# A change to a kernel

A Trainium2 kernel in Tile. Each change is traced through the code before it is run; then its result is given, and at the end why.

## The inputs

From the reference program:

~~~python
kernel_name = 'mk_metaformer_d2_conv_nchw128_0a6681'
~~~

The reference program's inputs, by name, type and shape:

~~~text
x: float32 [2, 128, 64, 64]
L0_conv_b1_offw: float32 [2, 128, 1, 1]
L0_conv_b1_offb: float32 [2]
L0_conv_b1_modw: float32 [1, 128, 1, 1]
L0_conv_b1_modb: float32 [1]
L0_conv_b1_regw: float32 [256, 128, 1, 1]
L0_conv_b1_gng: float32 [256]
L0_conv_b1_gnb: float32 [256]
L0_conv_b2_offw: float32 [2, 128, 1, 1]
L0_conv_b2_offb: float32 [2]
L0_conv_b2_modw: float32 [1, 128, 1, 1]
L0_conv_b2_modb: float32 [1]
L0_conv_b2_regw: float32 [256, 128, 1, 1]
L0_conv_b2_gng: float32 [256]
L0_conv_b2_gnb: float32 [256]
L0_conv_b3_offw: float32 [18, 128, 3, 3]
L0_conv_b3_offb: float32 [18]
L0_conv_b3_modw: float32 [9, 128, 3, 3]
L0_conv_b3_modb: float32 [9]
L0_conv_b3_regw: float32 [256, 128, 3, 3]
L0_conv_b3_gng: float32 [256]
L0_conv_b3_gnb: float32 [256]
L0_conv_b4_offw: float32 [98, 128, 7, 7]
L0_conv_b4_offb: float32 [98]
L0_conv_b4_modw: float32 [49, 128, 7, 7]
L0_conv_b4_modb: float32 [49]
L0_conv_b4_regw: float32 [256, 128, 7, 7]
L0_conv_b4_gng: float32 [256]
L0_conv_b4_gnb: float32 [256]
L0_conv_pool_w: float32 [256, 128, 1, 1]
L0_conv_pool_gng: float32 [256]
L0_conv_pool_gnb: float32 [256]
L0_conv_fuse_w: float32 [128, 1280, 1, 1]
L0_conv_fuse_gng: float32 [128]
L0_conv_fuse_gnb: float32 [128]
L0_ffn_router_w: float32 [128, 8]
L0_ffn_router_b: float32 [8]
L0_ffn_expert_w: float32 [8, 128, 128]
L0_ffn_expert_b: float32 [8, 128]
L1_conv_in_proj_w: float32 [512, 128]
L1_conv_dwconv_w: float32 [512, 1, 5, 5]
L1_conv_conv1d_w: float32 [256, 1, 4]
L1_conv_conv1d_b: float32 [256]
L1_conv_x_proj_w: float32 [40, 256]
L1_conv_dt_proj_w: float32 [256, 8]
L1_conv_dt_proj_b: float32 [256]
L1_conv_A_log: float32 [256, 16]
L1_conv_D: float32 [256]
L1_conv_out_proj_w: float32 [128, 256]
L1_conv_ca_fc1_w: float32 [16, 256]
L1_conv_ca_fc2_w: float32 [256, 16]
L1_conv_sa_conv_w: float32 [1, 2, 7]
L1_ffn_gate_w: float32 [64, 128]
L1_ffn_gate_b: float32 [64]
L1_ffn_weight1: float32 [64, 129, 512]
L1_ffn_weight2: float32 [64, 513, 128]
~~~

## The kernel

This version passes the check below. Parts that the changes do not touch are left out, as marked.

~~~python
import functools
from collections import deque
from contextlib import ExitStack
from itertools import chain
import concourse.bass as bass
import concourse.tile as tile
from concourse import mybir
from concourse._compat import with_exitstack
F32 = mybir.dt.float32
I32 = mybir.dt.int32
AF = mybir.ActivationFunctionType
ALU = mybir.AluOpType
AX = mybir.AxisListType
PSUM = bass.MemoryType.PSUM
ET = mybir.EngineType
DRAM = bass.MemoryType.DRAM
P = 128
B = 2
C = 128
H = W = 64
N = H * W
NT = N // P
GT = 4
# ... lines 24 to 28 left out
BRANCH = [(1, 0), (1, 0), (3, 1), (7, 3)]
TAPS = [(j, ky, kx, p) for j, (k, p) in enumerate(BRANCH) for ky in range(k) for kx in range(k)]
NTAP = len(TAPS)
FIRST = [0, 1, 2, 11]
NO = 3 * NTAP
# ... lines 34 to 36 left out
HID = 512
DS = 16
LC = 512
# ... lines 40 to 55 left out
class Env:
    def __init__(self, tc, ctx, d):
        self.tc, self.nc, self.d = tc, tc.nc, d
        cp = ctx.enter_context(tc.tile_pool(name="const", bufs=1))
        nc = self.nc
        self.ident = cp.tile([P, P], F32, name="ident")
        nc.sync.dma_start(out=self.ident, in_=d["c_ident"])
        self.gm16 = cp.tile([P, P], F32, name="gm16")
        nc.scalar.dma_start(out=self.gm16, in_=d["c_gm16"])
        self.gm8 = cp.tile([P, P], F32, name="gm8")
        nc.scalar.dma_start(out=self.gm8, in_=d["c_gm8"])
        self.zero = cp.tile([P, 512], F32, name="zero")
        nc.vector.memset(self.zero, 0.0)
# ... lines 69 to 74 left out
def token_norm_gen(env, pool, tag, src, dst, eps, act=False):
# ... lines 76 to 83 left out
    if act:
# ... lines 85 to 87 left out
        for j in range(GT):
            nc.scalar.activation(
                dst[:, j, :], src[:, j, :], AF.Identity, bias=nb[:, j : j + 1], scale=rs[:, j : j + 1]
# ... lines 91 to 100 left out
def transpose4(nc, ident, ps, srcs):
    for j, s in enumerate(srcs):
        nc.tensor.transpose(ps[:, j, :], s, ident)
def group_coefs_gen(env, pool, pp, mv, gamma, beta, gm, k, eps, tag):
# ... lines 105 to 107 left out
    ps = pp.tile([P, 2, k], F32, name=tag + "_ps", tag="m")
    nc.vector.tensor_copy(m, mv[:, :, 0])
    nc.tensor.matmul(ps[:, 0, :], gm, m, start=True, stop=True)
    for _ in range(4):
        yield
    nc.vector.tensor_copy(mg, ps[:, 0, :])
    nc.vector.tensor_tensor(d, m, mg, ALU.subtract)
    nc.vector.tensor_tensor(d, d, d, ALU.mult)
    nc.vector.tensor_tensor(d, d, mv[:, :, 1], ALU.add)
    nc.tensor.matmul(ps[:, 1, :], gm, d, start=True, stop=True)
    for _ in range(4):
        yield
    nc.vector.tensor_copy(v, ps[:, 1, :])
    yield from rstd_gen(nc, v, v, eps)
    yield
    nc.vector.tensor_tensor(sc, v, gamma, ALU.mult)
# ... lines 124 to 129 stand in the diff
    def add(self, *gens):
        self.todo.extend(gens)
    def step(self):
        while self.todo:
            try:
                return next(self.todo[0]) or SMALL
            except StopIteration:
                self.todo.popleft()
# ... lines 138 to 141 left out
def mixed(gens, n):
    todo, live = deque(gens), deque()
    while todo or live:
        if todo and len(live) < n:
            live.append(todo.popleft())
        gen = live.popleft()
        try:
            weight = next(gen)
            live.append(gen)
# ... lines 151 to 153 left out
def paced(gens, every, most, units):
    todo, live, last, since = deque(gens), deque(), None, every
    while todo or live:
        if todo and (since >= every or not live) and len(live) < most:
            last, since = todo.popleft(), 0
            live.append(last)
        n, gen = len(live), live.popleft()
        since += gen is last
        try:
            next(gen)
            live.append(gen)
# ... lines 165 to 170 left out
class L0Conv:
    def __init__(self, env, ctx):
        tc, nc, d = env.tc, env.nc, env.d
        self.env = env
        pool = lambda name, bufs, **kw: ctx.enter_context(tc.tile_pool(name=name, bufs=bufs, **kw))
        wp = pool("l0w", 1)
        self.dp = pool("l0d", 1, space=DRAM)
        self.gn = wp.tile([P, 2, 10], F32, name="gn")
        self.gnf = wp.tile([P, 2], F32, name="gnf")
        self.stats = [wp.tile([P, 8, NG, 6], F32, name=f"stats{b}") for b in range(B)]
        self.xm = [wp.tile([P, 1], F32, name=f"xm{b}") for b in range(B)]
        self.table = [self.dp.tile([TW * TW, 4 * C], F32, name=f"table{b}", tag=f"table{b}") for b in range(B)]
        self.yd = [self.dp.tile([8, P, N], F32, name=f"yd{b}", tag=f"yd{b}") for b in range(B)]
        self.xp = [self.dp.tile([P, H + 6, W + 6], F32, name=f"xp{b}", tag=f"xp{b}") for b in range(B)]
        self.fd = [self.dp.tile([P, N], F32, name=f"fd{b}", tag=f"fd{b}") for b in range(B)]
        dram = lambda name, shape, dt: self.dp.tile(shape, dt, name=name, tag=name)
        self.w4d = {(1, g): dram(f"w4d{g}", [P, GT, NTAP, 4], F32) for g in range(NG)}
        self.idxd = {(1, g): dram(f"idxd{g}", [P, GT, NTAP], I32) for g in range(NG)}
        self.normed = set()
# ... lines 190 to 201 left out
        self.sp = pool("l0n", 1)
# ... lines 203 to 215 left out
        for r, at in ((0, 0), (2, 26)):
# ... lines 217 to 273 left out
        yield from mixed([self.norm_group(b, g, self.sp, pp, tag, slack=2) for g in range(NG)], 2)
        yield from self.norm_end(b)
    def norm_group(self, b, g, sp, pp, tag, xc=None, xn=None, slack=0, put=None):
# ... lines 277 to 279 left out
        if xc is None:
            xc = sp.tile([P, 512], F32, name=f"xc{g % 2}")
            nc.sync.dma_start(out=xc, in_=env.d["x"][b, :, g * 512 : (g + 1) * 512])
            for _ in range(1 + slack):
                yield
        pt = pp.tile([P, GT, P], F32, name="nrm_pt", tag=tag)
        transpose4(nc, env.ident, pt, [xc[:, j * P : (j + 1) * P] for j in range(GT)])
        if xn is None:
            xn = sp.tile([P, GT, C], F32, name=f"xn{g % 2}")
        nc.scalar.copy(xn, pt)
# ... lines 290 to 294 left out
        at = self.padc[g % 2][:, :, 3 : 3 + W]
        nc.scalar.copy(at, pb.rearrange("p j (y x) -> p (j y) x", x=W))
        for dy in range(2):
            for dx in range(2):
                q = 2 * dy + dx
                to = tab[2 - dy : 2 - dy + H, 2 - dx : 2 - dx + W, q * C : (q + 1) * C]
                to = to.rearrange("(t two) x c -> two x t c", two=2)
                for yl in range(2):
# ... lines 303 to 305 left out
                    store() if put is None else put.append(store)
# ... lines 307 to 318 left out
    def offset_stream(self, runs, ahead=None):
# ... lines 320 to 337 left out
        for b, g, dst in runs:
            while not (ahead or b in self.normed):
                yield from piece()
            idx, w4 = dst or self.new_group(self.op)
            stage = ahead or self.rows(b, 8 * g)
# ... lines 343 to 356 left out
            for fill in FILLS:
# ... lines 358 to 369 left out
                todo.append((3 if len(self.p_f) > 1 else 0, fs))
                if len(self.p_f) == 1:
                    yield from piece()
            ahead = None
# ... lines 374 to 408 left out
    def products(self, po, name, wins):
# ... lines 410 to 419 left out
        one = (3, "23")
        taps = [(m, n, u, v) for m, u in enumerate(STREAMS[a]) for n, v in enumerate(STREAMS[b])]
        rank = lambda u, v: (u in MID and v in MID) + (u in one and v in one)
        taps.sort(key=lambda t: -rank(*t[2:]))
        todo = []
        for i, (m, n, u, v) in enumerate(taps):
            r = rank(u, v)
            at = 33 if r == 0 else 6 if r == 1 and i else 0
            todo.append(
# ... lines 429 to 438 left out
    def combine(self, fill, po, run, g, idx, w4, store):
        nc = self.env.nc
        two = lambda ap: ap.unsqueeze(1).to_broadcast([P, 2, NO])
        add = lambda out, x, y: nc.vector.tensor_tensor(out, x, y, ALU.add)
        one = lambda i: po[:, i, :]
# ... lines 444 to 446 left out
        def new(other):
            run["raw"] = self.op.tile([P, OT, NO], F32, name="raw")
            add(run["raw"], run["to"], two(other))
        def first():
            run["to"] = self.op.tile([P, OT, NO], F32, name="to")
            add(run["to"], two(one(0)), two(self.obias))
            add(run["to"][:, 0, :], run["to"][:, 0, :], one(1))
        def second():
            add(run["to"][:, 1, :], run["to"][:, 1, :], one(0))
            new(one(1))
        def third():
            add(run["raw"], run["raw"], po)
            return end(0)
        def fourth():
            new(one(0))
            add(run["raw"][:, 0, :], run["raw"][:, 0, :], one(1))
        def fifth():
            add(run["raw"][:, 1, :], run["raw"][:, 1, :], one(0))
            return end(1)
        return [(first, second, third, fourth, fifth)[FILLS.index(fill)]]
    def corners(self, y0, py, raw, idx, w4, store):
        nc, sp = self.env.nc, self.op
        yxm = sp.tile([P, 3, OT, NTAP], F32, name="yxm")
        for i, (k, _) in enumerate(BRANCH):
            o, n = 3 * FIRST[i], k * k
            for s in range(3):
# ... lines 473 to 479 left out
                else:
                    nc.scalar.activation(dst, src, AF.Sigmoid)
# ... lines 482 to 530 left out
    def run(self, build, after):
        env, tc, nc = self.env, self.env.tc, self.env.nc
        pools = lambda ctx: lambda name, bufs, **kw: ctx.enter_context(tc.tile_pool(name=name, bufs=bufs, **kw))
        with ExitStack() as ctx:
# ... lines 535 to 540 left out
            first = ctx.enter_context(ExitStack())
# ... lines 542 to 545 left out
            right = lambda name: pools(psum)(name, 1, space=PSUM, side="right")
            self.p_f = deque([right("l0po")])
            cur = self.new_group(self.ip)
            with (
                tc.tile_pool(name="nrm", bufs=3) as sp,
                tc.tile_pool(name="nrmp", bufs=4, space=PSUM) as pp,
            ):
                xs = []
# ... lines 554 to 595 left out
            def more():
# ... lines 597 to 599 left out
            conv, rest = Side(), Side()
            self.late, self.made = deque(), [0, 0]
            rest.add(self.norm(1, p_m, "misc"), more(), build)
            ahead = {}
# ... lines 604 to 614 left out
            rest.drain()
            psum.close()
            first.close()
            side = ctx.enter_context(tc.tile_pool(name="l0ps", bufs=2, space=PSUM))
# ... lines 619 to 629 left out
            rest.drain()
# ... lines 631 to 638 left out
    def sample(self, b, g, idx, w4, conv, rest, pace, after):
# ... lines 640 to 656 left out
        for br, (k, _) in enumerate(BRANCH):
            for t in range(FIRST[br], FIRST[br] + k * k):
# ... lines 659 to 673 left out
                pt = self.p_t.tile([P, GT, P], F32, name="pst")
# ... lines 675 to 687 left out
    def product(self, b, g, br, t, st):
        nc = self.env.nc
        self.made[b] += 1
        first, last = t == FIRST[br], t == FIRST[br] + BRANCH[br][0] ** 2 - 1
# ... lines 692 to 711 left out
    def finish(self, b, cp, fp, sp, pp, cs):
        env, nc, d = self.env, self.env.nc, self.env.d
        stats, xm = self.stats[b], self.xm[b]
        ps = lambda shape, name: pp.tile(shape, F32, name=name, tag="m")
# ... lines 716 to 749 left out
                ycs[g] = sp.tile([P, 8, cs], F32, name="yc", bufs=2)
# ... lines 751 to 756 left out
        held = deque()
# ... lines 758 to 797 left out
        for py in range(2):
# ... lines 799 to 804 left out
class L0Ffn:
    def __init__(self, env, wp):
        nc, d = env.nc, env.d
        self.env, self.used = env, 0
        self.rw = wp.tile([P, E0], F32, name="rw")
        self.rb = wp.tile([P, E0], F32, name="rb")
        self.ew = wp.tile([P, E0 * C], F32, name="ew")
        self.eb = wp.tile([E0, C], F32, name="eb")
        self.tri = wp.tile([P, E0, E0], F32, name="tri")
        nc.sync.dma_start(out=self.rw, in_=d["router_w"])
        nc.sync.dma_start(out=self.rb, in_=d["router_b"].partition_broadcast(P))
        nc.sync.dma_start(out=self.ew, in_=d["expert_w"])
        nc.sync.dma_start(out=self.eb, in_=d["expert_b"].rearrange("o (e c) -> (o e) c", c=C))
        nc.sync.dma_start(out=self.tri, in_=d["c_tri"].partition_broadcast(P))
# ... lines 819 to 824 left out
    def group(self, b, g, residual, norm, x2, sp, pp):
        env, nc = self.env, self.env.nc
        bank = lambda shape, name: pp.tile(shape, F32, name=name, tag="m")
# ... lines 828 to 831 left out
        pt = bank([P, GT, P], "pt")
# ... lines 833 to 861 left out
        s1 = sp.tile([P, GT], F32, name="s1")
# ... lines 863 to 885 left out
        nc.vector.reciprocal(s1, s1)
        nc.vector.tensor_tensor(gate, gate, s1.unsqueeze(2).to_broadcast([P, GT, E0]), ALU.mult)
        yield
        yield from self.take()
        pg = bank([E0, GT, P], "pg")
# ... lines 891 to 898 left out
        ws = sp.tile([P, GT, E0, C], F32, name="ws")
        for j in range(GT):
            for h in range(2):
                yield from self.take()
                px = bank([P, half, C], "px")
# ... lines 904 to 906 left out
                to, by = ws[:, j, h * half : (h + 1) * half, :], gate[:, j, h * half : (h + 1) * half]
# ... lines 908 to 916 left out
        po = bank([P, 512], "po")
        nc.tensor.matmul(po, self.eb, gtr, start=True, stop=False)
        for j in range(GT):
            for e in range(E0):
                nc.tensor.matmul(
                    po[:, j * P : (j + 1) * P],
                    ws[:, j, e, :],
# ... lines 924 to 931 left out
        xs = row("xs")
        nc.scalar.copy(xs.rearrange("p j t -> p (j t)"), po)
# ... lines 934 to 936 left out
        pq = bank([P, GT, P], "pq")
        transpose4(nc, env.ident, pq, [xs[:, j, :] for j in range(GT)])
# ... lines 939 to 944 left out
        yield from norm(b, xt, row("hn"), g, sp, bank, self, act)
PH, PW = 8, 6
KP = (PH + 4) * (PW + 4)
NI, NJ = H // PH, (W + PW - 1) // PW
NPATCH = NI * NJ
NPOS = PH * PW
CG = 128
YG = 64
TG = 32
ORDER = [2, 3, 0, 1]
# ... lines 955 to 964 left out
        for at in range(0, NPOS * TG, 512):
# ... lines 966 to 979 left out
class L1Conv:
    def __init__(self, env, dp, wp, x2, x3):
        nc, d = env.nc, env.d
        self.env, self.dp, self.x2, self.x3 = env, dp, x2, x3
        self.pos = dp.tile([512 // TG, KP, NPOS, TG], F32, name="pos")
        self.wp, self.hs = wp, {}
    def constants(self):
        nc, d, wp = self.env.nc, self.env.d, self.wp
        def load(name, shape, src=None):
            t = wp.tile(shape, F32, name="w_" + name)
# ... lines 990 to 992 left out
        self.c1b = load("conv1d_b", [P, 2])
        self.xpw = load("x_proj_w", [P, 2, 40])
        self.dtb = load("dt_proj_b", [P, 2])
        self.A = load("A_log", [P, 2, DS])
# ... lines 997 to 1016 left out
    def borders(self, b, hp):
        nc = self.env.nc
        hs = self.hs[b] = hp.tile([P, NJ, H + 4, PW + 4], F32, name="hs")
        for rest in (hs[:, :, 0:2, :], hs[:, :, H + 2 :, :], hs[:, 0, :, 0:2], hs[:, NJ - 1, :, PW:]):
            nc.vector.memset(rest, 0.0)
        yield
    def convs(self, b, sp, pp):
        env, nc, d = self.env, self.env.nc, self.env.d
        bank = lambda shape, name: pp.tile(shape, F32, name=name, tag="m")
        held = deque()
        def later(*todo):
            held.append(todo)
# ... lines 1029 to 1038 left out
        hs, own, tm, beside = self.hs[b], {}, {}, deque()
        def room():
            while len(held) > 1:
                for f in held.popleft():
                    f()
        halves = [o * CG // TG + q for o in ORDER for q in range(CG // TG)]
# ... lines 1045 to 1049 left out
        def matrices():
            if halves:
                q = halves.pop(0)
# ... lines 1053 to 1067 left out
        for at, o in enumerate(ORDER):
            X = sp.tile([KP, CG, NPATCH], F32, name="X", bufs=1)
            for p0 in range(0, NPATCH, 4):
                ps = bank([KP, 4, CG], "ps1")
                for k in range(4):
                    i, j = divmod(p0 + k, NJ)
                    patch = hs[:, j, PH * i : PH * i + PH + 4, :].rearrange("p y x -> p (y x)")
                    nc.tensor.matmul(ps[:, k, :], patch, own[o], start=True, stop=True)
                later(copy(X[:, :, p0 : p0 + 4], ps.rearrange("p k c -> p c k")))
# ... lines 1077 to 1079 left out
            for part in range(CG // YG):
                Y = sp.tile([NPATCH, NPOS // 2, 2, YG], F32, name="Y", bufs=1)
                YS = Y.rearrange("p s h c -> p h s c")
                ch = part * YG
                for c0 in range(0, YG, 8):
                    ps = bank([NPATCH, 8, NPOS], "ps2")
                    t = tm[(o * CG + ch + c0) // TG]
                    for c in range(8):
                        nc.tensor.matmul(
                            ps[:, c, :], X[:, ch + c0 + c, :], t[:, :, c0 % TG + c], start=True, stop=True
                        )
                    later(copy(YS[:, :, :, c0 : c0 + 8], ps.rearrange("p c (h s) -> p h s c", h=2)))
# ... lines 1092 to 1102 left out
                for py in range(PH // 2):
                    img = sp.tile([P, NI, W], F32, name="img", tag="io", bufs=3)
                    for x0, nx in ((0, 4), (4, 2)):
                        ps = bank([P, nx, NPATCH], "ps3")
                        for x in range(nx):
                            two = Y[:, py * PW + x0 + x, :, :].rearrange("p h c -> p (h c)")
                            nc.tensor.transpose(ps[:, x, :], two, env.ident[:NPATCH, :NPATCH])
                        nj = NJ if x0 + nx <= W - PW * (NJ - 1) else NJ - 1
                        to = view(img, x0, [(W, NI), (PW, nj), (1, nx)])
                        todo = [copy(to, ps.rearrange("p x (i j) -> p i j x", j=NJ)[:, :, 0:nj, :])]
                        if x0:
                            for h in range(2):
                                row = dst[:, py + h * PH // 2, :, :]
                                todo.append(functools.partial(nc.sync.dma_start, out=row, in_=img[h * YG : (h + 1) * YG]))
# ... lines 1117 to 1130 left out
            if at == 1:
                beside.append(self.position_attention(b, zst, sp, bank, room))
            if at == 2:
                beside.append(mixed([self.channel_stats(b, 0, g, st, sp) for g in range(NG)], 2))
        yield from mixed([self.channel_stats(b, 1, g, st, sp) for g in range(NG)], 3)
        yield from self.channel_attention(b, st, sp, bank)
    def norm(self, b, x, hn, g, sp, bank, banks, act):
        env, nc, hs = self.env, self.env.nc, self.hs[b]
# ... lines 1139 to 1141 left out
        pb = bank([P, GT, P], "pb")
# ... lines 1143 to 1146 left out
        nc.scalar.copy(
            hs[:, 1:NJ, rows, 0:PW].rearrange("p j y x -> p y j x"),
            pb[:, :, 4:W].rearrange("p y (j x) -> p y j x", x=PW),
        )
        nc.scalar.copy(hs[:, 0, rows, 2:PW], pb[:, :, 0:4])
        banks.give()
        nc.scalar.copy(hs[:, 0 : NJ - 1, rows, PW : PW + 4], hs[:, 1:NJ, rows, 0:4])
        yield
    def channel_stats(self, b, half, g, st, sp):
        nc = self.env.nc
        xs = sp.tile([P, 512], F32, name="xst", tag="io", bufs=3)
        nc.sync.dma_start(out=xs, in_=self.xsd[b][half * P : (half + 1) * P, g * 512 : (g + 1) * 512])
        for _ in range(3):
            yield
        nc.vector.tensor_reduce(st[:, half, 0, g : g + 1], xs, AX.X, ALU.add)
        nc.vector.tensor_reduce(st[:, half, 1, g : g + 1], xs, AX.X, ALU.max)
        yield
    def channel_attention(self, b, st, sp, bank):
        nc = self.env.nc
        one = lambda shape, name: sp.tile(shape, F32, name=name, bufs=1)
        amp = one([P, 2, 2], "amp")
# ... lines 1168 to 1172 left out
        p1 = bank([16, 2], "p1")
        for half in range(2):
            nc.tensor.matmul(p1, self.fc1[:, half, :], amp[:, half, :], start=half == 0, stop=half == 1)
        r1, r2 = one([16, 2], "r1"), one([16, 2], "r2")
        nc.scalar.activation(r1, p1, AF.Sigmoid)
        nc.vector.tensor_tensor(r2, r1, p1, ALU.mult)
        yield
        p2 = bank([P, 2, 2], "p2")
        for half in range(2):
            nc.tensor.matmul(p2[:, half, :], self.fc2[:, half * P : (half + 1) * P], r2, start=True, stop=True)
        ca = one([P, 2], "ca")
        nc.vector.tensor_reduce(ca, p2, AX.X, ALU.add)
        nc.scalar.activation(ca, ca, AF.Sigmoid)
        nc.vector.tensor_tensor(self.w1[b], self.c1w, ca.unsqueeze(2).to_broadcast([P, 2, 4]), ALU.mult)
        yield
    def position_attention(self, b, zst, sp, bank, room):
        nc = self.env.nc
        zz = sp.tile([NPATCH, 2, NPOS], F32, name="zz", bufs=1)
        for s, op in enumerate((ALU.add, ALU.max)):
            nc.vector.tensor_reduce(zz[:, s, :], zst[:, s, :, :].rearrange("p o s -> p s o"), AX.X, op)
        nc.vector.tensor_scalar(zz[:, 0, :], zz[:, 0, :], 1.0 / 256, None, ALU.mult)
# ... lines 1194 to 1196 left out
        for s in range(2):
            img = att[s, 3 : 3 + N].rearrange("(i y x) -> i y x", y=PH, x=W)
            for i in range(NI):
                src = zz[NJ * i : NJ * (i + 1), s, :].rearrange("p (y x) -> p y x", x=PW)
# ... lines 1201 to 1207 left out
        yield from mixed([self.position_weights(b, g, sp, bank, room) for g in range(NG)], 3)
    def position_weights(self, b, g, sp, bank, room):
# ... lines 1210 to 1218 left out
        room()
        pa = bank([1, 512], "pa")
        nc.tensor.matmul(pa, self.saw, sh, start=True, stop=True)
        row = sp.tile([1, 512], F32, name="row", tag="io", bufs=3)
        nc.scalar.activation(row, pa, AF.Sigmoid)
        nc.sync.dma_start(out=self.sad[b][:, g * 512 : (g + 1) * 512], in_=row)
        yield
    def tap_sums(self, b, xc, xs, zz, sa, wk):
        nc, halves = self.env.nc, range(2)
        tap = [wk("tap0"), wk("tap1")]
        w1 = lambda half, t: self.w1[b][:, half, t : t + 1]
        for h in halves:
            bias = self.c1b[:, h : h + 1]
            nc.scalar.activation(xs[:, h, :], xc[:, h, 0:LC], AF.Identity, scale=w1(h, 0), bias=bias)
            nc.scalar.mul(tap[h][:, 0, :], xc[:, h, 1 : 1 + LC], w1(h, 1))
            yield
        for t in range(2):
            for h in halves:
                nc.gpsimd.tensor_tensor(xs[:, h, :], xs[:, h, :], tap[h][:, t, :], ALU.add)
                if t == 0:
                    nc.scalar.mul(tap[h][:, 1, :], xc[:, h, 2 : 2 + LC], w1(h, 2))
                yield
        for h in halves:
            nc.gpsimd.tensor_tensor(zz[:, h, :], zz[:, h, :], sa, ALU.mult)
            yield
            u = xs[:, h, :]
            nc.vector.scalar_tensor_tensor(u, xc[:, h, 3 : 3 + LC], w1(h, 3), u, ALU.mult, ALU.add)
        yield
        yield
        s1, s2 = wk("sg1"), wk("sg2")
        nc.scalar.activation(s1, xs, AF.Sigmoid)
        nc.scalar.activation(s2, zz, AF.Sigmoid)
        yield
        yield
        for h in halves:
            nc.gpsimd.tensor_tensor(xs[:, h, :], xs[:, h, :], s1[:, h, :], ALU.mult)
            yield
        yield
        self.s2 = s2
# ... lines 1258 to 1285 stand in the diff
        yield
        for h in halves:
            nc.gpsimd.tensor_tensor(xs[:, h, :], xs[:, h, :], s1[:, h, :], ALU.mult)
            yield
        yield
        self.s2 = s2
    def prepare(self, b, k, sp, pp, res):
        env, nc = self.env, self.env.nc
        l0 = k * LC
        bank = lambda shape, name: pp.tile(shape, F32, name=name, tag="m")
        wk = lambda name: sp.tile([P, 2, LC], F32, name=name, tag="wk", bufs=3)
        xc = sp.tile([P, 2, LC + 3], F32, name="xc", bufs=1)
        xsd = self.xsd[b].rearrange("(h p) l -> p h l", p=P)
        if k:
            nc.sync.dma_start(out=xc, in_=xsd[:, :, l0 - 3 : l0 + LC])
        else:
            nc.gpsimd.memset(xc[:, :, 0:3], 0.0)
            nc.sync.dma_start(out=xc[:, :, 3:], in_=xsd[:, :, 0:LC])
# ... lines 1304 to 1315 stand in the diff
        else:
            yield from self.tap_sums(b, xc, xs, zz, sa, wk)
        s2 = self.s2
# ... lines 1319 to 1324 stand in the diff
        bc = self.dp.tile([DS, LC], F32, name=f"bc{b}_{k}", tag=f"bc{b}_{k}")
        nc.sync.dma_start(out=bc, in_=xd[8 : 8 + DS, :])
        res.update(bc=bc)
        yield
        pt = bank([P, GT, 40], "pt")
        for j in range(GT):
            nc.tensor.transpose(pt[:, j, :], xd[:, j * P : (j + 1) * P], env.ident[0:40, 0:40])
        yield
        ct = sp.tile([P, GT, DS], F32, name="ct")
        nc.scalar.copy(ct, pt[:, :, 8 + DS :])
        res.update(ct=ct)
        v = wk("v")
        pd = []
        for h in halves:
            pd.append(bank([P, LC], "pd"))
            nc.tensor.matmul(pd[h], self.dtw[:, h * P : (h + 1) * P], xd[0:8, :], start=True, stop=True)
            nc.gpsimd.tensor_tensor(zz[:, h, :], zz[:, h, :], s2[:, h, :], ALU.mult)
            yield
        for h in halves:
            nc.scalar.activation(v[:, h, :], pd[h], AF.Identity, bias=self.dtb[:, h : h + 1])
            yield
        e, q = wk("e"), wk("q")
        nc.scalar.activation(e, v, AF.Abs)
        nc.scalar.activation(e, e, AF.Exp, scale=-1.0)
        yield from gap(3)
# ... lines 1350 to 1352 left out
        dl = sp.tile([P, 2, LC], F32, name="delta")
        du = sp.tile([P, 2, LC], F32, name="du")
        ts = [dl, du] * 2
        for i, (sc, _, add) in enumerate(SQUARES):
            nc.scalar.activation(ts[i], e, AF.Square, bias=self.sqb[:, i : i + 1], scale=sc)
            yield
            if i:
                nc.vector.scalar_tensor_tensor(q, ts[i - 1], SQUARES[i - 1][2], q, ALU.add, ALU.mult)
        yield
        nc.vector.scalar_tensor_tensor(q, ts[-1], SQUARES[-1][2], q, ALU.add, ALU.mult)
        yield
        nc.vector.scalar_tensor_tensor(dl, v, 0.0, q, ALU.max, ALU.add)
        yield from gap(2)
        for h in halves:
# ... lines 1367 to 1373 stand in the diff
            nc.vector.memset(state, 0.0)
        dg = sp.tile([P, 2, P], F32, name="dg", bufs=1)
        for h in range(2):
            nc.vector.tensor_scalar(dg[:, h, :], env.ident, self.D[:, h : h + 1], None, ALU.mult)
# ... lines 1378 to 1388 stand in the diff
                k, half, n = units[u]
                dbs[u] = sp.tile([P, LC], F32, name="db", bufs=AHEAD + 1)
                nc.gpsimd.tensor_tensor(dbs[u], pieces[k]["du"][:, half, :], rows.pop(u), ALU.mult)
        def decay(u):
            if u < len(units):
                k, half, n = units[u]
                das[u] = ps.tile([P, LC], F32, name="da")
                dl = pieces[k]["dl"][:, half, :]
                nc.scalar.activation(das[u], dl, AF.Exp, scale=self.A[:, half, n : n + 1])
        fetched = 0
        def fetch(u):
            nonlocal fetched
            while fetched <= min(u, len(units) - 1):
                k, half, n = units[fetched]
                if "bc" not in pieces.get(k, {}):
                    break
                rows[fetched] = sp.tile([P, LC], F32, name="bcb", bufs=BCB)
                nc.sync.dma_start(out=rows[fetched], in_=pieces[k]["bc"][n].partition_broadcast(P))
# ... lines 1407 to 1419 stand in the diff
            for j in range(cut, GT):
                nc.scalar.activation(ws[u][:, j, :], ht[:, j, :], AF.Copy, scale=ct[:, j, n : n + 1])
        def add(u):
            k, half, n = units[u]
            if n == 0:
                py[k] = ps.tile([P, LC], F32, name="py", bufs=1)
                nc.tensor.matmul(py[k], dg[:, half, :], pieces[k]["xs"][:, half, :], start=True, stop=False)
            w = ws.pop(u)
            for j in range(GT):
                nc.tensor.matmul(
                    py[k][:, j * P : (j + 1) * P],
                    w[:, j, :],
                    env.ident,
                    is_transpose=True,
                    start=False,
                    stop=n == DS - 1 and j == GT - 1,
                )
        def gate(u):
            k, half, n = units[u]
# ... lines 1439 to 1445 stand in the diff
        fetch(BCB - 3)
        for u in range(AHEAD):
            drive(u)
        decay(0)
        decay(1)
        side, keep, credit = Side(), None, 0
        for u, (k, half, n) in enumerate(units):
            state = states[k // NK]
            if k and half == 0 and n == 5:
                side.todo.appendleft(project(k - 1))
            last = n == DS - 4 and half == 1
            if last and k == NK - 1:
                rest.drain()
            if k + 1 < B * NK and k + 1 not in pieces and (k != NK - 1 or not rest.todo):
                gen, pieces[k + 1] = nxt(k + 1)
                side.add(gen)
# ... lines 1462 to 1468 stand in the diff
            if last:
                side.drain()
                fetch(u + BCB - 2)
            drive(u + AHEAD)
            if keep:
                nc.gpsimd.tensor_copy(*keep)
            keep = state[:, half, n : n + 1], hs[u][:, LC - 1 : LC]
            decay(u + 2)
# ... lines 1477 to 1481 left out
            adds.append((u + (4 if n == 0 else 3), add, u))
            if n == DS - 1:
                adds.append((u + 4, gate, u))
            for _ in range(2 if rest.todo or k != NK - 1 else 4):
                side.step()
            credit += 1
            while credit > 0 and rest.todo:
                credit -= rest.step()
# ... lines 1490 to 1493 left out
        for _ in project(B * NK - 1):
            pass
    def project(self, b, k, ys, sp, pp):
        nc = self.env.nc
        xr = sp.tile([P, 2, LC], F32, name="xr", tag="wk", bufs=3)[:, 0, :].rearrange("p (j c) -> p j c", j=GT)
        nc.sync.dma_start(out=xr, in_=self.x2[b][:, k * GT : (k + 1) * GT, :])
        yield
        po = pp.tile([P, GT, P], F32, name="po", tag="m")
        for j in range(GT):
            for half in range(2):
                nc.tensor.matmul(
                    po[:, j, :],
                    ys[:, half, j * P : (j + 1) * P],
                    self.ow[:, half, :],
                    start=half == 0,
                    stop=half == 1,
                )
        yield
        yield
        yield
        nc.vector.tensor_tensor(xr, xr, po, ALU.add)
        nc.sync.dma_start(out=self.x3[b][:, k * GT : (k + 1) * GT, :], in_=xr)
        yield
    def run(self, after, ahead):
        tc = self.env.tc
# ... lines 1519 to 1533 stand in the diff
EARLY = 9
LATE = 4
class L1Ffn:
    def __init__(self, env, ctx):
        self.env, self.ctx = env, ctx
        self.early, self.w1 = None, []
    def fetch(self, pool):
        c = len(self.w1)
        w1 = pool.tile([P, EC, HID], F32, name="wt")
        src = self.env.d["weight1"][c * EC : (c + 1) * EC, 0:C, :].rearrange("e p h -> p e h")
        self.env.nc.sync.dma_start(out=w1, in_=src)
        self.w1.append(w1)
    def ahead(self):
        if self.early is None:
            self.early = self.ctx.enter_context(self.env.tc.tile_pool(name="f1x", bufs=EARLY, side="right"))
        if len(self.w1) < EARLY:
            self.fetch(self.early)
    def run(self, x3, out):
        tc, nc, d = self.env.tc, self.env.nc, self.env.d
        env = self.env
        with ExitStack() as ctx:
            wp = ctx.enter_context(tc.tile_pool(name="f1w", bufs=1))
            late = ctx.enter_context(tc.tile_pool(name="f1y", bufs=LATE))
            G = wp.tile([P, N], F32, name="G")
            s1 = wp.tile([P, 1], F32, name="s1")
# ... lines 1559 to 1561 left out
            pq = ctx.enter_context(tc.tile_pool(name="f1q", bufs=1, space=PSUM))
            pd = pq.tile([P, P], F32, name="pd")
            self.gate(x3, G, s1, pd, late)
            hp = ctx.enter_context(tc.tile_pool(name="f1h", bufs=1))
            ob = [hp.tile([P, P], F32, name=f"ob{b}") for b in range(B)]
            ip = ctx.enter_context(tc.tile_pool(name="f1i", bufs=6))
# ... lines 1568 to 1575 left out
            with (
                tc.tile_pool(name="f1o", bufs=3) as sp,
                tc.tile_pool(name="f1op", bufs=4, space=PSUM) as pp,
# ... lines 1579 to 1592 left out
    def gate(self, x3, G, s1, pd, late):
        env, tc, nc, d = self.env, self.env.tc, self.env.nc, self.env.d
        with (
            tc.tile_pool(name="f1r", bufs=1) as rp,
            tc.tile_pool(name="f1s", bufs=2) as sp,
            tc.tile_pool(name="f1p", bufs=2, space=PSUM) as pp,
        ):
# ... lines 1600 to 1617 left out
            for g in range(NG):
# ... lines 1619 to 1629 left out
                nc.scalar.activation(lg[:, g * 512 : (g + 1) * 512], pl, AF.Identity, bias=gb)
# ... lines 1631 to 1634 left out
            nc.vector.tensor_reduce(s1, mx, AX.X, ALU.max)
            nc.vector.tensor_scalar(s1, s1, -1.0, None, ALU.mult)
            total = rp.tile([P, 1], F32, name="total")
            nc.scalar.activation(lg, lg, AF.Exp, bias=s1, accum_out=total)
# ... lines 1639 to 1642 left out
            for g in range(NG):
# ... lines 1644 to 1646 left out
                pt = pp.tile([P, GT, P], F32, name="pgt", tag="pb")
                transpose4(nc, env.ident, pt, [G[:, (g * GT + j) * P : (g * GT + j + 1) * P] for j in range(GT)])
                gt = sp.tile([P, GT, P], F32, name="gt")
                nc.vector.tensor_copy(gt, pt)
# ... lines 1651 to 1664 left out
    def experts(self, hp, pd, ob, w2b, late, then):
# ... lines 1666 to 1687 left out
        with (
            tc.tile_pool(name="f1b", bufs=2) as bp,
            tc.tile_pool(name="f1hp", bufs=2, space=PSUM) as pp,
            tc.tile_pool(name="f1op1", bufs=1, space=PSUM) as po,
        ):
# ... lines 1693 to 1700 left out
            for q in range(K):
# ... lines 1702 to 1707 left out
                hs = bp.tile([P, HID], F32, name="hs")
                nc.vector.tensor_tensor(hs, ph, w1b[:, q, :], ALU.add)
                nc.scalar.activation(hs, hs, AF.Gelu)
                pt = pp.tile([P, NHC, P], F32, name="pt")
                for c in range(NHC):
                    nc.tensor.transpose(pt[:, c, :], view(hs, c, [(NHC, P)]), env.ident)
                to = view(own, q * EQ * P, [(P + R, EQ), (B, NHC), (1, B)])
                nc.vector.tensor_copy(to, view(pt, 0, [(R, EQ), (P, NHC), (1, B)]))
# ... lines 1716 to 1739 left out
                nc.vector.tensor_tensor(ob[b][mine, :], pa[mine, :], w2b[mine, :], ALU.add)
@with_exitstack
def metaformer_kernel(ctx: ExitStack, tc: tile.TileContext, d: dict, out: bass.AP):
    env = Env(tc, ctx, d)
    dp = ctx.enter_context(tc.tile_pool(name="x", bufs=1, space=DRAM))
    tile_d = lambda shape, name: [dp.tile(shape, F32, name=f"{name}{b}", tag=f"{name}{b}") for b in range(B)]
    x2, x3 = tile_d([P, NT, C], "x2_"), tile_d([P, NT, C], "x3_")
    keep = ctx.enter_context(tc.tile_pool(name="keep", bufs=1))
# ... lines 1748 to 1754 stand in the diff
                    keep = yield from conv.finish(b, hp, sp, sp, pp, 512)
                yield from mixer.borders(b, hp)
                residual = lambda b, g, sp: conv.residual(b, g, keep, sp)
                with tc.tile_pool(name=f"f0w{b}", bufs=1) as wp, tc.tile_pool(name=f"f0s{b}", bufs=2) as sp:
                    ffn = L0Ffn(env, wp)
                    groups = [ffn.group(b, g, residual, mixer.norm, x2[b], sp, pp) for g in range(NG)]
                    yield from paced(groups, 12, 4, 0.5)
                with tc.tile_pool(name=f"cv{b}", bufs=2) as sp:
                    yield from mixer.convs(b, sp, pp)
        conv = L0Conv(env, l0)
        conv.run(chain(mixer.constants(), position_matrices(env, mixer.pos)), after)
        mixer.run(functools.partial(after, 1), last.ahead)
    last.run(x3, out)
def _layout(i):
# ... lines 1769 to 1771 left out
    wmat, bias = [], []
    for j, (k, _) in enumerate(BRANCH):
        ow, ob = a[f"L0_conv_b{j + 1}_offw"], a[f"L0_conv_b{j + 1}_offb"]
        w = np.concatenate([ow[0::2], ow[1::2], a[f"L0_conv_b{j + 1}_modw"]], 0)
        wmat.append(w.transpose(1, 2, 3, 0))
        bias += [ob[0::2], ob[1::2], a[f"L0_conv_b{j + 1}_modb"]]
# ... lines 1778 to 1781 left out
    d["obias"] = np.concatenate(bias)
# ... lines 1783 to 1785 left out
    halves = lambda v: v.reshape(2, P).T
    names = ["b1", "b2", "b3", "b4", "pool"]
    d["gn"] = np.stack(
        [np.concatenate([halves(a[f"L0_conv_{n}_{s}"]) for n in names], 1) for s in ("gng", "gnb")], 1
# ... lines 1790 to 1801 left out
    d["conv1d_b"] = halves(a["L1_conv_conv1d_b"])
    d["x_proj_w"] = rows(a["L1_conv_x_proj_w"].T)
    d["dt_proj_w"] = a["L1_conv_dt_proj_w"].T
    d["dt_proj_b"] = halves(a["L1_conv_dt_proj_b"])
    d["A_log"] = rows(a["L1_conv_A_log"])
    d["D"] = halves(a["L1_conv_D"])
# ... lines 1808 to 1816 left out
    d["c_ident"] = np.eye(P, dtype=np.float32)
    for n in (16, 8):
        same = part[:, None] // n == part[None, :] // n
# ... lines 1820 to 1827 left out
def kernel(**inputs):
# ... lines 1829 to 1834 left out
    d = {
        k[3:]: nc.dram_tensor(k, v.shape, _mybir.dt.from_np(v.dtype), kind="ExternalInput").ap()
# ... lines 1837 to 1843 left out
~~~

## The check

Each version is built for the chip and then run in the instruction-level simulator with its race detector on. The run must end, and the outputs must be finite and agree with the reference within bounds. A version can fail by a data race, a semaphore race, a deadlock, NaN or inf, wrong values, a read of memory that it has not written, or a refusal by the build. The simulator fills memory that was never written with NaN and refuses most reads of bytes that still belong to an earlier tile. Tile gives a tile its slot at its first write; tiles of one tag take their slots in the order in which the code first writes them, while other ready work may be reordered; a deadlock over slots is found when the kernel is built.

## Change 1, to the kernel above

~~~diff
--- before.py
+++ after.py
@@ -124,6 +124,13 @@
     nc.vector.tensor_tensor(d, mg, sc, ALU.mult)
     nc.vector.tensor_tensor(sh, beta, d, ALU.subtract)
     return sc, sh
+class Banks:
+    def __init__(self, two, one):
+        self.two, self.one, self.i = two, one, 0
+    def tile(self, shape, dtype, name, tag):
+        self.i += 1
+        third = self.i % 3 == 0
+        return (self.one if third else self.two).tile(shape, dtype, name=name, tag="z" if third else tag)
 class Side:
     def __init__(self):
         self.todo = deque()
@@ -1258,28 +1265,22 @@
     def taps(self, b, k, xc, xs, zz, sa, sp, bank, wk):
         env, nc, halves = self.env, self.env.nc, range(2)
         if k == 0:
-            self.wd = self.room().tile([P, 2, 4, P], F32, name="wd")
+            self.wd = self.extra.tile([P, 2, 4, P], F32, name="wd")
             for h in halves:
                 for t in range(4):
                     nc.scalar.mul(self.wd[:, h, t, :], env.ident, self.w1[b][:, h, t : t + 1])
                 yield
-        s1, pc = wk("sg1"), []
+        s1 = wk("sg1")
         for h in halves:
-            pc.append(bank([P, LC], "pc"))
+            pc = bank([P, LC], "pc")
             for t in range(4):
-                nc.tensor.matmul(pc[h], self.wd[:, h, t, :], xc[:, h, t : t + LC], start=t == 0, stop=t == 3)
+                nc.tensor.matmul(pc, self.wd[:, h, t, :], xc[:, h, t : t + LC], start=t == 0, stop=t == 3)
+                yield
                 yield
             nc.gpsimd.tensor_tensor(zz[:, h, :], zz[:, h, :], sa, ALU.mult)
-            if h:
-                yield
-                yield
-            for i in range(h):
-                nc.scalar.activation(xs[:, i, :], pc[i], AF.Identity, bias=self.c1b[:, i : i + 1])
-        for h in halves:
-            bias = self.c1b[:, h : h + 1]
-            if h:
-                nc.scalar.activation(xs[:, h, :], pc[h], AF.Identity, bias=bias)
-            nc.scalar.activation(s1[:, h, :], pc[h], AF.Sigmoid, bias=bias)
+            nc.scalar.activation(xs[:, h, :], pc, AF.Identity, bias=self.c1b[:, h : h + 1])
+        yield
+        nc.scalar.activation(s1, xs, AF.Sigmoid)
         yield
         s2 = wk("sg2")
         nc.scalar.activation(s2, zz, AF.Sigmoid)
@@ -1304,12 +1305,15 @@
         def gap(n):
             for _ in range(n):
                 yield
-        yield from gap(11)
-        zz = sp.tile([P, 2, LC], F32, name="zc")
+        yield from gap(3 if b else 11)
+        third = b and k % 3 == 1
+        zz = (self.extra if third else sp).tile([P, 2, LC], F32, name="zc", bufs=1 if third else 2)
         nc.sync.dma_start(out=zz, in_=self.zsd[b].rearrange("(h p) l -> p h l", p=P)[:, :, l0 : l0 + LC])
         sa = sp.tile([P, LC], F32, name="sab", tag="one", bufs=1)
         nc.sync.dma_start(out=sa, in_=self.sad[b][0, l0 : l0 + LC].partition_broadcast(P))
         halves = range(2)
+        if b and k == 0:
+            self.extra = self.room()
         xs = sp.tile([P, 2, LC], F32, name="xs")
         if b:
             yield from self.taps(b, k, xc, xs, zz, sa, sp, bank, wk)
@@ -1319,6 +1323,8 @@
         px = bank([40, LC], "px")
         for h in halves:
             nc.tensor.matmul(px, self.xpw[:, h, :], xs[:, h, :], start=h == 0, stop=h == 1)
+            if b and not h:
+                yield
         yield from gap(2)
         xd = sp.tile([40, LC], F32, name="xd", tag="one", bufs=1)
         nc.scalar.copy(xd, px)
@@ -1367,7 +1373,7 @@
             nc.gpsimd.tensor_tensor(du[:, h, :], dl[:, h, :], xs[:, h, :], ALU.mult)
             yield
         res.update(xs=xs, zz=zz, dl=dl, du=du)
-    def scan(self, sp, ps, pp, rest, ahead):
+    def scan(self, sp, ps, pt, pz, pp, rest, ahead):
         env, nc = self.env, self.env.nc
         states = [sp.tile([P, 2, DS], F32, name=f"state{b}", bufs=1) for b in range(B)]
         for state in states:
@@ -1378,11 +1384,12 @@
         NK = N // LC
         def nxt(k):
             res = {}
-            return self.prepare(k // NK, k % NK, sp, pp, res), res
+            return self.prepare(k // NK, k % NK, sp, pt if k >= NK else pp, res), res
         gen, res = nxt(0)
         for _ in gen:
             pass
         units = [(k, half, n) for k in range(B * NK) for half in range(2) for n in range(DS)]
+        first = NK * 2 * DS
         pieces, das, dbs, rows, hs, hts, ws = {0: res}, {}, {}, {}, {}, {}, {}
         def drive(u):
             if u < len(units):
@@ -1407,13 +1414,17 @@
                 fetched += 1
         adds, py = deque(), {}
         def turn(u):
-            hts[u] = ps.tile([P, GT, P], F32, name="ht")
+            if u >= first and u % 3 == 2:
+                hts[u] = pz.tile([P, GT, P], F32, name="ht", tag="z")
+            else:
+                hts[u] = ps.tile([P, GT, P], F32, name="ht")
             h = hs.pop(u)
             transpose4(nc, env.ident, hts[u], [h[:, j * P : (j + 1) * P] for j in range(GT)])
         def weigh(u):
             k, half, n = units[u]
             ct, ht = pieces[k]["ct"], hts.pop(u)
-            ws[u] = sp.tile([P, GT, P], F32, name="w", bufs=4)
+            more = u >= first and u % 2
+            ws[u] = (self.extra if more else sp).tile([P, GT, P], F32, name="w", bufs=2 if more else 4)
             cut = 2 if k < NK else 1
             by = ct[:, 0:cut, n : n + 1].to_broadcast([P, cut, P])
             nc.vector.tensor_tensor(ws[u][:, 0:cut, :], ht[:, 0:cut, :], by, ALU.mult)
@@ -1439,7 +1450,7 @@
             y = pieces[k]["zz"][:, half, :]
             nc.vector.tensor_tensor(y, y, py.pop(k), ALU.mult)
         def project(k):
-            return self.project(k // NK, k % NK, pieces[k]["zz"], sp, pp)
+            return self.project(k // NK, k % NK, pieces[k]["zz"], sp, pt if k >= NK - 1 else pp)
         def flush(u):
             while adds and adds[0][0] <= u:
                 adds[0][1](adds.popleft()[2])
@@ -1462,7 +1473,8 @@
             fetch(u + BCB - 2)
             if k >= NK and u % 24 == 12:
                 ahead()
-            hs[u] = sp.tile([P, LC], F32, name="h", bufs=3)
+            more = u >= first and u % 2
+            hs[u] = (self.extra if more else sp).tile([P, LC], F32, name="h", bufs=2 if more else 3)
             nc.vector.tensor_tensor_scan(
                 hs[u], das.pop(u), dbs.pop(u), state[:, half, n : n + 1], ALU.mult, ALU.add
             )
@@ -1519,15 +1531,19 @@
         with (
             tc.tile_pool(name="scs", bufs=2) as sp,
             tc.tile_pool(name="scp", bufs=2, space=PSUM) as ps,
-            tc.tile_pool(name="scm", bufs=3, space=PSUM) as pp,
+            tc.tile_pool(name="scm", bufs=2, space=PSUM) as pt,
+            tc.tile_pool(name="scz", bufs=1, space=PSUM) as pz,
+            ExitStack() as more,
         ):
+            pp = Banks(pt, pz)
+            self.room = lambda: more.enter_context(tc.tile_pool(name="scx", bufs=1))
             self.dtw = sp.tile([8, 256], F32, name="dtw", bufs=1)
             self.ow = sp.tile([P, 2, P], F32, name="ow", bufs=1)
             self.env.nc.sync.dma_start(out=self.dtw, in_=self.env.d["dt_proj_w"])
             self.env.nc.sync.dma_start(out=self.ow, in_=self.env.d["out_proj_w"])
             rest = Side()
             rest.add(after(pp))
-            self.scan(sp, ps, pp, rest, ahead)
+            self.scan(sp, ps, pt, pz, pp, rest, ahead)
 EC = 4
 EQ = 16
 NHC = HID // P
@@ -1748,7 +1764,6 @@
     last = L1Ffn(env, ctx)
     with tc.manual_schedule(engines={ET.PE, ET.DVE, ET.Activation, ET.Pool, ET.SP}), ExitStack() as l0:
         mixer = L1Conv(env, dp, keep, x2, x3)
-        mixer.room = lambda: ctx.enter_context(tc.tile_pool(name="wd", bufs=1, side="right"))
         def after(b, pp):
             with tc.tile_pool(name=f"hp{b}", bufs=1) as hp:
                 with tc.tile_pool(name=f"fin{b}", bufs=1) as sp:
~~~

### Trace

1. Hunks in order.
- `Banks`: every third `tile()` call goes to `one` under tag "z", the others to `two` under their own tag.
- `taps`: `wd` comes from `self.extra`. One `pc` per half, two yields per matmul, one Identity read of PSUM per half. Sigmoid then reads `xs`.
- `prepare`: gap 3 for b=1; `zc` in `extra` (bufs=1) for k%3==1; `self.extra = self.room()` at b=1, k=0; a yield between the two `px` matmuls.
- `scan`: new signature; b=1 prepares use `pt`; `ht` uses `pz` when u%3==2; odd `w` and `h` use `extra`; `project` uses `pt` from k=NK-1.
- `run`: "scm" drops to 2 banks, "scz" is 1, the `more` stack holds "scx". The right-side "wd" pool is removed.

2. PSUM banks. "scp" holds `ht` 2, `da` 2, `py` 1, which is 5. "scm" adds 2 and "scz" adds 1, giving 8, as before (5+3). Each tile, such as [P,GT,P] F32, is 2 KiB, one bank. It fits exactly.

3. Pool nesting. Is "scx" opened while the `after` generator holds open pools beneath it? `nxt(k + 1)` for k=NK-1 runs only under `not rest.todo`, so `hp1`, `f0w1`, `cv1` are closed. `more` is the last context entered, so it closes before "scz". The left-side stack order holds. "f1x" is on the right and unaffected.

4. First use of `self.extra`. It is set in prepare(8) before `xs`. `third` at k=0 evaluates 0%3==1, false, so `zz` does not need it there. `weigh` and `h` use it from u>=256. `side.drain()` in the `last` unit of chunk 7 (half 1, n=12, u=252) has finished prepare(8). The name exists in time. `wd` is written by `nc.scalar.mul` before its matmuls.

5. SBUF. "scx" is wd 4096 + zc 4096 + w 2*2048 + h 2*2048 = 16384 bytes. "f1x" is 9*8192 = 73728. Sum 90112 above "scs". During `rest` the same region holds hs 11*68*10*4 = 29920, X 128*88*4 = 45056, Y 24*2*64*4 = 12288, io 3*2048 = 6144, already 93408 without `own` and `tm`. "f1x" opens only at k>=NK, so the two peaks do not coincide. The batch 1 peak is lower than one already accepted.

6. `zc` with gap 3. Could the DMA for chunk k+1 wait on a slot that only a later project frees? project(k-1) enters the side at n=5 of chunk k. The new DMA comes at side step 4, about n=1.
- Chunk 9 goes to `extra`, fresh.
- Chunk 10 goes to sp: holders are zz(8), live, and zz(7), released by project(7) in chunk 8. Free.
- Chunk 11: zz(10) live, zz(8) released in chunk 9. Free.
- Chunk 12 goes to `extra`, zz(9) released in chunk 10.
- Chunk 13: zz(11) live, zz(10) released. Chunk 14: zz(11) released. Chunk 15 goes to `extra`, zz(12) released.
- Chunk 8: sp holds zz(6) and zz(7). If `rest` were empty at the very start of chunk 7, this SP DMA would precede project(6), and `bcb` fetches would queue behind it. Rows fetched ahead by BCB-2 units cover some of that. BCB is left out. `rest.drain()` in unit `last` suggests `rest` normally lasts into chunk 7. This remains a modest risk.

7. Two "m" banks in batch 1. project is put in front of prepare at n=5. After 10 side steps prepare has used 3 gap yields and 7 of the 8 yields of h=0, so only `pc` of h=0 is open. `po` takes the second bank. Its eight matmuls run together and DVE reads it three yields later. Then `pc` h=1 follows the Identity read of h=0. The bad case would be `po` arriving while both `pd` banks await ACT: PE would stall, and ACT's weigh copies wait on PE. The step count puts `pd` well after project's last step, which closes it.

8. `px`: h=0 matmul, yield, h=1 matmul. `start=h == 0` keeps one accumulation group in its own bank, and the reads of both `pc` banks were issued before. Its partial sum is safe from another group's start, since two live tiles never share a bank, consistent with the Trainium skill's PSUM page on zero regions.

9. `pc` arithmetic. xs = pc + bias; then s1 = Sigmoid(xs), previously Sigmoid(pc + bias). Same value. `xs` is then multiplied by s1. The gpsimd op touches only SBUF `zz` and `sa`, legal for that engine. `s1` is one [P,2,LC] activation, matching the xs shape.

10. `ht`. u=256 and 258 go to ps, 257 (257%3==2) to pz, 260 to pz. Its predecessor in z is a `Banks` tile of `rest`, prepare(7) or project(6), all issued before. From project(7) on and from prepare(8) on, `pt` is used. No later user of z but `ht`. Consumption is in u order.

11. Odd `w`: add(u) is due at u+3 for n>0, and odd u has odd n. w(u+4) cannot be written before iteration u+4, so two slots suffice. Even `w` has four. Odd `h`: readers are turn(u) and Pool's `keep` copy at u+1; h(u+4) is the next in that slot. The turn call line is left out, but a delay of four units would already exceed the due time of add(u). `state` is unchanged.

12. `Banks` during batch 0. Tiles n, n+1 go to "m", n+2 to "z". Would a long-lived z tile block? `group_coefs_gen` puts matmul 1 four yields after matmul 0 into the same `ps`; FFN `po` accumulates 33 matmuls. If three further banks are called before such a z tile's last matmul, PE would wait on itself: a build deadlock. With one free set of three slots that was avoidable; now it is strict. Whether `po` yields inside its loop is in lines left out, as are the limit of `take` and the weight of each rest step. For `group_coefs_gen` the side adds roughly two steps per unit, and prepare calls `px`, `pt`, `pd`, `pd` over about six steps, so a clash needs a particular phase. The printed lines do not establish one.

13. `Banks.tile(shape, F32, name=, tag=)`: all printed callers pass exactly these. No `bufs` keyword appears on a bank call.

14. Weighing: no printed line gives a certain fault. The riskiest new access is a write of the single z bank by `Banks` while an accumulating tile still holds it, which would appear as a deadlock at the build. For batch 1, z is closed by `pt if k >= NK - 1 else pp` together with `not rest.todo`. Forecast: it passes, with deadlock the main alternative.

Verdict before the run: it passes the check (chance of passing: 70 in 100).

### Result

The version deadlocked.

~~~text
DeadlockException: Deadlock detected!
Tile pd_34432 (needed by I-34433, InstMatmult from kernel.py::1346) is waiting for a slot of tag 'z' of pool 'scz' (bufs=1); all of that tag's slots are held by pfo_34362.
Tile yc_34495 (needed by I-34496, InstDMACopy from kernel.py::759) is waiting for a slot of tag 'yc' (without tag= or offset=, a tile's tag is its name) of pool 'fin1' (bufs=2); all of that tag's slots are held by yc_34240, yc_34360.
Tile db_34535 (needed by I-34536, InstTensorTensor from kernel.py::1398) is waiting for a slot of tag 'db' (without tag= or offset=, a tile's tag is its name) of pool 'scs' (bufs=4); all of that tag's slots are held by db_34408, db_34443, db_34470, db_34508.
If the tiles on a line above must be live at the same time, raise bufs= for their tag or give some of them another tag.
  line 1855, in kernel: with _tile.TileContext(nc) as tc:
~~~

## Trying a fix

Step 12 found the strict rotation: here `pd_34432` draws a third call, so it waits on tag 'z', bufs=1, held by `pfo_34362`; `yc` (bufs=2) and `db` (bufs=4) likely wait behind it. Putting all three slots under tag "m", batch 1's extra `ht` included, restores free choice.

~~~diff
--- before.py
+++ after.py
@@ -125,11 +125,4 @@
     nc.vector.tensor_tensor(sh, beta, d, ALU.subtract)
     return sc, sh
-class Banks:
-    def __init__(self, two, one):
-        self.two, self.one, self.i = two, one, 0
-    def tile(self, shape, dtype, name, tag):
-        self.i += 1
-        third = self.i % 3 == 0
-        return (self.one if third else self.two).tile(shape, dtype, name=name, tag="z" if third else tag)
 class Side:
     def __init__(self):
@@ -1374,5 +1367,5 @@
             yield
         res.update(xs=xs, zz=zz, dl=dl, du=du)
-    def scan(self, sp, ps, pt, pz, pp, rest, ahead):
+    def scan(self, sp, ps, pp, rest, ahead):
         env, nc = self.env, self.env.nc
         states = [sp.tile([P, 2, DS], F32, name=f"state{b}", bufs=1) for b in range(B)]
@@ -1385,5 +1378,5 @@
         def nxt(k):
             res = {}
-            return self.prepare(k // NK, k % NK, sp, pt if k >= NK else pp, res), res
+            return self.prepare(k // NK, k % NK, sp, pp, res), res
         gen, res = nxt(0)
         for _ in gen:
@@ -1416,5 +1409,5 @@
         def turn(u):
             if u >= first and u % 3 == 2:
-                hts[u] = pz.tile([P, GT, P], F32, name="ht", tag="z")
+                hts[u] = pp.tile([P, GT, P], F32, name="ht", tag="m")
             else:
                 hts[u] = ps.tile([P, GT, P], F32, name="ht")
@@ -1451,5 +1444,5 @@
             nc.vector.tensor_tensor(y, y, py.pop(k), ALU.mult)
         def project(k):
-            return self.project(k // NK, k % NK, pieces[k]["zz"], sp, pt if k >= NK - 1 else pp)
+            return self.project(k // NK, k % NK, pieces[k]["zz"], sp, pp)
         def flush(u):
             while adds and adds[0][0] <= u:
@@ -1532,9 +1525,7 @@
             tc.tile_pool(name="scs", bufs=2) as sp,
             tc.tile_pool(name="scp", bufs=2, space=PSUM) as ps,
-            tc.tile_pool(name="scm", bufs=2, space=PSUM) as pt,
-            tc.tile_pool(name="scz", bufs=1, space=PSUM) as pz,
+            tc.tile_pool(name="scm", bufs=3, space=PSUM) as pp,
             ExitStack() as more,
         ):
-            pp = Banks(pt, pz)
             self.room = lambda: more.enter_context(tc.tile_pool(name="scx", bufs=1))
             self.dtw = sp.tile([8, 256], F32, name="dtw", bufs=1)
@@ -1544,5 +1535,5 @@
             rest = Side()
             rest.add(after(pp))
-            self.scan(sp, ps, pt, pz, pp, rest, ahead)
+            self.scan(sp, ps, pp, rest, ahead)
 EC = 4
 EQ = 16
~~~

While `rest` runs, the pool is again the accepted three-slot one, so `pd` may take any free bank. In batch 1 the side work holds at most two and `ht` one. PSUM stays 5 + 3 = 8 banks. What remains is the early `zc` DMA of chunk 8, which could deadlock if `rest` empties before project(6), and the SBUF total of "scx" with "f1x". Both look unlikely, so a pass is the more probable outcome. Chance of passing: 80 in 100.

The patched version passed the check.

The run confirms that one three-slot tag "m" lets the build order the program and that every checked output agrees; the patched version was not run on a chip. That `yc` and `db` wait behind the same circle was a guess: the message lists the three waits but does not join them, and most lines of `finish` are left out. The patch cures the fault. It gives up the bank kept apart for batch 1's extra `ht`, which now competes with `prepare` and `project`. The pass does not show when `rest` empties relative to project(6).

## Why change 1 failed

A tile bound to a one-slot tag waits for that slot's last reader, even while other banks are free. `third = self.i % 3 == 0` in `Banks.tile` binds by call count, so each such call needs the tile of three calls earlier released. Before the change, `bufs=3` under one tag let a request take any free bank, and that protected these lines. Likely the holder's release was ordered behind the blocked work on the in-order queues; the lines that make and read `pfo` are left out, so this last link is inferred.

On a chip. The build stops while the instructions are being ordered, so no program exists and nothing reaches a chip.

The trace in hindsight. Step 12 asked the right question, whether a long-lived z tile would block, then closed it with "The printed lines do not establish one", and step 14 forecast a pass. It assumed a clash needed "a particular phase". `Banks` counts calls from two interleaved sources: `rest.add(after(pp))` and the scan's own side work. Which tile draws z depends on how they interleave, and that can differ from chunk to chunk of batch 0. In batch 0 `prepare` makes four such calls per chunk, for `px`, `pt` and twice for `pd`, and `project` adds `po` for chunks 0 to 6, so the scan has many chances to draw z.

Step 12 also named only `group_coefs_gen` and the FFN `po` as holders. It did weigh the calls of `prepare` against the other stream, but it ended the danger at the z tile's "last matmul". A slot is released only after the tile's last reader, so a reader that is itself held up on another queue keeps z occupied as well. The `pfo` tiles of the `finish` stream, with its `held` deque and two `yc` slots, were not considered.

Step 2's total of 8 banks is right but says nothing about which request may use which bank. Step 10 cleared z only for batch 1's `ht`; the reported clash is with a `rest` tile.

To carry over. When a change splits one pool tag with several slots into separate tags chosen by a fixed rule, such as a call counter, check each tag by itself against the longest-lived tile of every generator that can draw it; an unchanged total of banks does not show that the order of requests can be met.
